# A change to a kernel

A Trainium2 kernel in raw Bass. Each change is traced through the code before it is run; then its result is given, and at the end why.

## The inputs

From the reference program:

~~~python
kernel_name = 'mk_conv_preact_d4_conv_nchw16_r4_758e38'
~~~

The reference program's inputs, by name, type and shape:

~~~text
x: float32 [8, 16, 128, 128]
L0_conv_weights: float32 [16, 16, 3, 3]
L0_conv_biases: float32 [16]
L2_conv_weight: float32 [16, 16, 3, 3]
L3_conv_K: float32 [3, 3, 16, 16]
~~~

## The kernel

This version passes the check below. Parts that the changes do not touch are left out, as marked.

~~~python
import concourse.bass as bass
import numpy as np
from concourse import mybir
from contextlib import ExitStack
B, C, H, W = 8, 16, 128, 128
G = 8
GC = C // G
EPS = 1e-5
TAPS = 3
WIN = 8
OUT_ROWS = WIN - TAPS + 1
NBLK = -(-H // OUT_ROWS)
LAST_ROW = H + 1 - WIN
OP = OUT_ROWS * C
FULL = (NBLK - 1) * OUT_ROWS
SPLIT_G = [(0, 4), (4, 4), (8, 4), (12, 4), (16, 4), (20, 2)]
NG = len(SPLIT_G)
WN = TAPS * OP
NMAT = 4
ROUNDS = C // (2 * NMAT)
NCHK = C // NMAT
STEPS = 5
# ... lines 23 to 35 left out
    row, ch = q // C, q % C
# ... lines 37 to 61 left out
def at(per, b, n=0):
    return b * per + n
# ... lines 64 to 67 left out
def build(nc, x, w0, b0, w2, w3, consts, y, rows_dram):
    f32, f32r = mybir.dt.float32, mybir.dt.float32r
    ALU, ACT, AX = mybir.AluOpType, mybir.ActivationFunctionType, mybir.AxisListType
    ctx = ExitStack()
    with ctx:
        def sb(name, shape, dt=f32):
            return ctx.enter_context(nc.sbuf_tensor(name, shape, dt))
        def pb(name, shape):
            return ctx.enter_context(nc.psum_tensor(name, shape, f32))
        def sem(name):
            return ctx.enter_context(nc.semaphore(name))
# ... lines 79 to 87 left out
        ones_mean = sb("ones_mean", [128, 128])
        ones_var = sb("ones_var", [128, 128])
# ... lines 90 to 96 left out
        class Conv:
            def __init__(self, name, weights, d=None):
# ... lines 99 to 112 left out
                self.s_sum = sem(f"sum_{name}_ready")
# ... lines 114 to 121 left out
                self.s_chain = sem(f"chain_{name}")
        class Lodger:
            def __init__(self, name, own, host):
                self.name, self.base = name, own.base
                self.win, self.d, self.out, self.w, self.scaled = host.win, host.d, host.out, host.w, host.scaled
                self.col = sb(f"col_{name}", [128, 16])
                self.mv = sb(f"mv_{name}", [128, 2, 2])
                self.bn = sb(f"bn_{name}", [128, NBLK // 3 + 1, 6])
                self.s_stat, self.s_sum, self.s_ve, self.s_sd = own.s_stat, own.s_sum, own.s_ve, own.s_sd
                self.s_fix, self.s_w, self.s_dh, self.s_dl = own.s_fix, own.s_w, own.s_dh, own.s_dl
                self.s_acc, self.s_out, self.s_chain = own.s_acc, own.s_out, own.s_chain
        cA, cC = Conv("A", w0), Conv("C", w2)
        cD = Conv("D", w3, cA.d)
        cA1 = Lodger("A1", cA, cC)
        s_pad = sem("pad_C_ready")
        bias = sb("bias", [OP, 1])
# ... lines 138 to 149 stand in the diff
        top = sb("top", [2 * C, 1])
        diag = sb("diag", [2 * C, 2 * C])
        norms = sb("norms", [128, C])
        scl = sb("scl", [128, 4, C])
        conv_ps = [pb(f"conv_ps{i}", [128, 4, W]) for i in range(2)]
        R_ps = [pb(f"R_ps{s}", [128, NMAT, 128]) for s in range(2)]
        V_ps = [pb(f"V_ps{s}", [128, NMAT, 128]) for s in range(2)]
        win_ps = pb("win_ps", [128, 512])
        row_ps = pb("row_ps", [128, 512])
# ... lines 159 to 162 left out
        sB_bn, sB_sum, sB_ve, sB_sd = (sem(f"rows_B_{n}") for n in ("stat", "sum", "var", "sqrt"))
        sC_bn, sC_sum, sC_ve, sC_sd = (sem(f"rows_C_{n}") for n in ("stat", "sum", "var", "sqrt"))
        s_chainB = sem("chain_B")
# ... lines 166 to 169 left out
        s_V0 = sem("V0_ready")
        s_abs = sem("abs_sums_ready")
        s_nT = sem("norms_transposed")
        s_dg = sem("diag_ready")
        s_nB = sem("norms_spread")
        s_sc = sem("scales_ready")
        s_V0s = sem("V0_scaled")
# ... lines 177 to 184 stand in the diff
        s_x2 = sem("x2_ready")
        s_ycol = sem("y_column_ready")
        s_y = sem("y_stored")
        s_yrow = sem("y_last_row_stored")
# ... lines 189 to 199 left out
        n_xs = NCHK + 2
# ... lines 201 to 220 left out
        def rows_from_windows(eng, b, g, done=s_x1, first=0):
            if g == first:
                wait(eng, s_keep, at(1, b))
                wait(eng, s_U, at(NCHK, b - 1, 2))
# ... lines 225 to 227 left out
            for k in range(k0, k0 + kn):
# ... lines 229 to 231 left out
                else:
                    first_row = FULL - (LAST_ROW + 1)
                    eng.dma_start(x1[FULL:H, :, :], out[first_row * C:OP, k, :]).then_inc(s_x1, 16)
        def store_x2(sp, b, ch):
            if ch == 0:
                wait(sp, cC.s_win, at(16 * n_x2, b))
            sp.wait_ge(s_x2, at(NCHK, b, ch + 1))
            cs = slice(NMAT * ch, NMAT * (ch + 1))
            sp.dma_start(rows_dram[1:H + 1, cs, :], x2[:, cs, :]).then_inc(s_xs, 16)
        def store_x2_edges(sp, b):
            sp.wait_ge(s_x2, at(NCHK, b, NCHK))
            sp.dma_start(rows_dram[0:1, :, :], x2[H - 1:H, :, :]).then_inc(s_xs, 16)
            sp.dma_start(rows_dram[H + 1:H + 2, :, :], x2[0:1, :, :]).then_inc(s_xs, 16)
# ... lines 245 to 309 left out
        class Chain:
            def __init__(self, eng, s, per, b, done=0):
                self.eng, self.s, self.per, self.b, self.n = eng, s, per, b, done
            def __call__(self, ins):
                self.n += 1
                ins.then_inc(self.s, 1)
                self.eng.wait_ge(self.s, at(self.per, self.b, self.n))
# ... lines 317 to 319 left out
        NWIN_1, NWIN_2, NWIN_3 = 3, 8, 5
        NWIN = NWIN_1 + NWIN_2 + NWIN_3 + 2
        def is_tail(c, b):
            return c is cD and isinstance(b, int) and b == B - 1
        def shares(dve, link, c, b, main, last):
            rows, j = (OP, 2) if is_tail(c, b) else (128, 0)
            link(dve.tensor_tensor(col(c, PART, rows=rows), last, share[0:rows, j + 1:j + 2], ALU.mult))
            dve.scalar_tensor_tensor(col(c, SUM, rows=rows), main, share[0:rows, j:j + 1],
                                     col(c, PART, rows=rows), ALU.mult, ALU.add).then_inc(c.s_stat, 1)
        def win_stats_1(dve, c, b, *parts):
            n, last = (n_x3 if c is cD else n_x), NBLK // 3
            tail = is_tail(c, b)
            rows, src = (OP, cC.out) if tail else (128, c.win)
            for part in parts:
                turn = b if c is cD or (isinstance(b, int) and b == 0) else b - 1
                if c is cA1 and part < 2:
                    dve.wait_ge(*((s_xsp1, 16 * n_xs_sp), (s_xpool1, 16 * n))[part])
                elif c is cA and part == 0:
                    dve.wait_ge(s_xsp, at(16 * n_xs_sp, turn, 16 * n_xs_sp))
                elif not tail and c is not cA1 and part == (1 if c is cA else 0):
                    dve.wait_ge(c.s_win, at(16 * n, turn, 16 * n))
                for j in (range(3), range(3, 6), range(6, last))[part]:
                    if tail:
                        dve.wait_ge(cC.s_out, at(NG, b, (3 * j + 2) // SPLIT_G[0][1] + 1))
                    dve.bn_stats(c.bn[0:rows, j, :], src[:, 3 * j:3 * j + 3, :])
                if part == 2:
                    link = Chain(dve, c.s_chain, NWIN, b)
                    link(dve.bn_stats(c.bn[0:rows, last, :], src[:, NBLK - 1, :]))
                    dve.memset(col(c, SPARE), 0.0)
                    dve.bn_aggr(c.mv[0:rows, 0, :], c.bn[0:rows, 0:last, :])
                    link(dve.bn_aggr(c.mv[0:rows, 1, :], c.bn[0:rows, last, :]))
                    shares(dve, link, c, b, c.mv[0:rows, 0, 0:1], c.mv[0:rows, 1, 0:1])
                    assert link.n == NWIN_1
        def win_stats_2(dve, c, b):
            link = Chain(dve, c.s_chain, NWIN, b, NWIN_1)
            rows = OP if is_tail(c, b) else 128
            dve.wait_ge(c.s_sum, at(2, b, 1))
            link(dve.tensor_copy(col(c, MEAN), win_ps[:, 0:1]))
            dev2 = col(c, DEV, 2, rows=rows)
            link(dve.tensor_scalar(dev2, c.mv[0:rows, :, 0], col(c, MEAN, rows=rows), None, ALU.subtract))
            link(dve.tensor_tensor(dev2, dev2, dev2, ALU.mult))
            link(dve.tensor_tensor(dev2, dev2, c.mv[0:rows, :, 1], ALU.add))
            shares(dve, link, c, b, col(c, DEV, rows=rows), col(c, DEV + 1, rows=rows))
            link(dve.tensor_scalar(col(c, ADD, 2), edge_drop, col(c, MEAN), None, ALU.mult))
            link(dve.tensor_scalar(col(c, NEG), col(c, MEAN), -1.0, None, ALU.mult))
            if is_tail(c, b):
                dve.wait_ge(s_tail[0], 16 * n_tail[0])
            first = dve.tensor_scalar(c.win[:, 0, :], c.win[:, 0, :], edge_keep[:, 0:1], col(c, ADD),
                                      ALU.mult, ALU.add)
            if is_tail(c, b):
                first.then_inc(s_first, 1)
            if c is not cD:
                link(dve.tensor_tensor(col(c, OUTB, rows=OP), col(c, MEAN, rows=OP), bias[:, :], ALU.add))
            else:
                link(dve.tensor_copy(col(c, OUTB), col(c, MEAN)))
            if is_tail(c, b):
                dve.wait_ge(s_first, 1)
                dve.memset(col(c, SPARE), 0.0).then_inc(c.s_fix, 1)
            else:
                last_window(dve, c).then_inc(c.s_fix, 1)
            assert link.n == NWIN_1 + NWIN_2
# ... lines 381 to 390 stand in the diff
            conv_weights(dve, Chain(dve, c.s_chain, NWIN, b, NWIN - 2), c, b, col(c, INV))
        def conv_weights(dve, link, c, b, inv):
            if c is not cA1:
                wait(dve, c.s_acc, at(NG, b))
            if c is cC and isinstance(b, int) and b == 0:
                dve.wait_ge(cA.s_acc, 2 * NG)
            link(dve.scalar_tensor_tensor(c.scaled[:, :], c.base[:, :], inv, residual, ALU.mult, ALU.add))
            link(dve.tensor_copy(c.w[:, 0, :], c.scaled[:, :]))
            dve.tensor_tensor(c.w[:, 1, :], c.scaled[:, :], c.w[:, 0, :].bitcast(f32), ALU.subtract)\
                .then_inc(c.s_w, 1)
        def low_parts(dve, c, b, g):
            k0, kn = SPLIT_G[g]
            dve.wait_ge(c.s_dh, at(NG, b, g + 1))
            dve.scalar_tensor_tensor(c.d[:, 1, k0:k0 + kn, 1:W + 1], c.win[:, k0:k0 + kn, :], col(c, MEAN),
                                     c.d[:, 0, k0:k0 + kn, 1:W + 1].bitcast(f32),
                                     ALU.subtract, ALU.subtract).then_inc(c.s_dl, 1)
        def high_parts(act, c, b, g):
            k0, kn = SPLIT_G[g]
            if c is cD:
                if isinstance(b, int) and b + 2 >= B:
                    act.wait_ge(cA.s_acc, at(NG, B))
                else:
                    act.wait_ge(cA.s_acc, at(NG, b + 2, g + 1))
            if is_tail(c, b) and g == 2:
                act.wait_ge(s_tail[1], 16 * n_tail[1])
            if is_tail(c, b) and g == 4:
                act.wait_ge(s_tail[2], 16 * n_tail[2])
            if is_tail(c, b) and g == 5:
                act.wait_ge(s_last, 1)
            if g == 0:
                act.wait_ge(c.s_fix, at(1, b, 1))
                if c is not cA1:
                    wait(act, c.s_acc, at(NG, b))
                if c is cC and isinstance(b, int) and b == 0:
                    act.wait_ge(cA.s_acc, 2 * NG)
                if c is cA:
                    wait(act, cD.s_acc, at(NG, b - 2))
                if c is cC:
                    act.wait_ge(c.s_win, at(16 * n_x2, b, 16 * n_x2))
            act.activation(c.d[:, 0, k0:k0 + kn, 1:W + 1], c.win[:, k0:k0 + kn, :], ACT.Identity,
                           bias=col(c, NEG)).then_inc(c.s_dh, 1)
        def win_mean(pe, c, b):
            rows = OP if is_tail(c, b) else 128
            pe.wait_ge(c.s_stat, at(2, b, 1))
            pe.matmul(win_ps[:, 0:1], same_group[0:rows, :], col(c, SUM, rows=rows), start=True, stop=True)\
                .then_inc(c.s_sum, 1)
        def win_var(pe, c, b):
            rows = OP if is_tail(c, b) else 128
            pe.wait_ge(c.s_stat, at(2, b, 2))
            pe.matmul(win_ps[:, 1:2], same_group[0:rows, :], col(c, SUM, rows=rows), start=True, stop=True)\
# ... lines 441 to 456 stand in the diff
                                   mean.unsqueeze(2).broadcast_to([128, G, 2]), ALU.subtract))
            link(dve.scalar_tensor_tensor(sq, d, float(GC * W // 2), d, ALU.mult, ALU.mult))
# ... lines 459 to 478 stand in the diff
            if g == 0:
                pe.wait_ge(c.s_w, at(1, b, 1))
            pe.wait_ge(c.s_dl, at(NG, b, g + 1))
            if c is cC:
                pe.wait_ge(s_pad, at(NG, b, g + 1))
            if beside and g < 2:
                pe.wait_ge(s_V0, at(NCHK, b + 1, 2 + g + 1))
            elif g >= 2:
                pe.wait_ge(c.s_out, at(NG, b, g - 1))
            elif prev is not None:
                pe.wait_ge(prev[0].s_out, at(NG, prev[1], NG - 1 + g))
            n = 0
            for dx in range(TAPS):
                for wp, dp in ((0, 0), (0, 1), (1, 0)):
                    ins = pe.matmul(conv_ps[g % 2][0:OP, 0:kn, :], c.w[:, wp, dx * OP:(dx + 1) * OP],
                                    c.d[:, dp, k0:k0 + kn, dx:dx + W], start=n == 0, stop=n == 8)
                    n += 1
            ins.then_inc(c.s_acc, 1)
        def conv_out(act, c, b, g):
            k0, kn = SPLIT_G[g]
            act.wait_ge(c.s_acc, at(NG, b, g + 1))
            if g == 0:
# ... lines 501 to 509 left out
                if c is cD:
                    wait(act, s_y, at(16 * n_y, b))
            wn = W - 1 if c is cD else W
            act.activation(c.out[:, k0:k0 + kn, 0:wn], conv_ps[g % 2][0:OP, 0:kn, 0:wn], ACT.Identity,
                           bias=col(c, OUTB, rows=OP)).then_inc(c.s_out, 1)
        def copy_column(pool, out, in_):
# ... lines 516 to 519 left out
            else:
                ones = ones.unsqueeze(2)
            return pool.tensor_tensor(out, in_, ones, ALU.mult)
        def y_column(pool, i):
# ... lines 524 to 537 stand in the diff
            if prev and nxt2:
                for g in SP_X:
                    load_x(sp, i + 2, g)
            store_x2(sp, i, 0)
# ... lines 542 to 549 left out
            for g in range(NG):
                load_x2(sp, i, g)
            if prev:
                store_y(sp, i - 1)
# ... lines 554 to 560 stand in the diff
            ins.then_inc(s_Gr, 1)
        def pe_norms(pe, b, prev, nxt):
            wait(pe, s_x2, at(NCHK, b))
            for ch in range(NCHK):
                if ch == NCHK - 1:
                    pe_gram(pe, b, 0)
                pe.wait_ge(s_DN, at(NCHK, b, ch + 1))
# ... lines 568 to 572 left out
                for m in range(NMAT):
                    ins = pe.transpose(T_ps[ch][:, m, :], DN[:, NMAT * ch + m, :], ident)
                ins.then_inc(s_T, 1)
            pe_gram(pe, b, 1)
            for g in range(NG):
                if nxt and prev and g == 1:
                    win_mean(pe, cA, b + 1)
                if prev:
                    conv_group(pe, cC, b - 1, g, None, True)
                if g == 2:
                    pe.wait_ge(s_abs, at(1, b, 1))
                    pe.transpose(row_ps[0:2 * C, 128:256], sums[:, :, :].rearrange("p a c -> p (a c)"), ident)\
                        .then_inc(s_nT, 1)
                if g == 3:
# ... lines 587 to 620 stand in the diff
                if prev and nxt and g == 2:
# ... lines 622 to 642 stand in the diff
            i = B - 1
            for g in range(NG):
                conv_group(pe, cC, i, g, (cD, i - 1))
            win_mean(pe, cD, i)
            win_var(pe, cD, i)
# ... lines 648 to 652 left out
        def act_norms(act, b, prev, nxt):
            for ch in range(NCHK):
                act.wait_ge(s_T, at(NCHK, b, ch + 1))
                act.activation(V[ch][:, :, :], T_ps[ch][:, :, :], ACT.Copy).then_inc(s_V0, 1)
            for g in range(NG):
                if prev and g < 2:
                    high_parts(act, cC, b - 1, 2 + 2 * g)
                    high_parts(act, cC, b - 1, 3 + 2 * g)
                if prev:
# ... lines 662 to 672 stand in the diff
            wait(act, s_xs, at(16 * n_xs, b))
            c1 = NMAT * NCHK // 2
# ... lines 675 to 705 stand in the diff
                if nxt and g == 0:
                    act_sqrt(act, sB_ve, sB_sd, tB[:, 3, :], tB[:, 2, :], i + 1)
                if g == 3:
                    act_sqrt(act, sC_ve, sC_sd, tC[:, 3, :], tC[:, 2, :], i)
            high_parts(act, cC, i, 0)
            high_parts(act, cC, i, 1)
        def act_end(act):
            i = B - 1
            for g in range(2, NG):
                high_parts(act, cC, i, g)
            for g in range(NG):
                conv_out(act, cC, i, g)
            win_sqrt(act, cD, i)
            for g in range(NG):
                high_parts(act, cD, i, g)
# ... lines 721 to 727 stand in the diff
            for ch in range(NCHK):
                dve.wait_ge(s_DN, at(NCHK, b, ch + 1))
                dve.tensor_reduce(sums[:, 0, NMAT * ch:NMAT * (ch + 1)], DN[:, NMAT * ch:NMAT * (ch + 1), :],
                                  AX.X, ALU.add, apply_absolute_value=True)
            if prev:
                low_parts(dve, cC, b - 1, 2)
                low_parts(dve, cC, b - 1, 3)
            for ch in range(NCHK):
                dve.wait_ge(s_V0, at(NCHK, b, ch + 1))
                ins = dve.tensor_reduce(sums[:, 1, NMAT * ch:NMAT * (ch + 1)], V[ch][:, :, :],
                                        AX.X, ALU.add, apply_absolute_value=True)
            ins.then_inc(s_abs, 1)
            if prev:
                low_parts(dve, cC, b - 1, 4)
                low_parts(dve, cC, b - 1, 5)
            dve.wait_ge(s_nT, at(1, b, 1))
            link(dve.tensor_reduce(top[:, :], row_ps[0:2 * C, 128:256], AX.X, ALU.max))
            dve.tensor_scalar(diag[:, :], ident[0:2 * C, 0:2 * C], top[:, :], None, ALU.mult)\
                .then_inc(s_dg, 1)
            if nxt and prev:
# ... lines 748 to 788 stand in the diff
                                  U[ch][:, :, :], ALU.add).then_inc(s_x2, 1)
        def dve_rows_C_mean(dve, link, b):
            row_stats_2(dve, link, sC_bn, sC_sum, tC, b)
            link(dve.tensor_tensor(pick[:, 0, :], tC[:, 0, :], onehot, ALU.mult))
            link(dve.tensor_reduce(col(cC, MEAN), pick[:, 0, :], AX.X, ALU.add))
            dve.tensor_scalar(col(cC, NEG), col(cC, MEAN), -1.0, None, ALU.mult).then_inc(cC.s_fix, 1)
            link(dve.tensor_copy(col(cC, OUTB), col(cC, MEAN)))
        def dve_rows_C_weights(dve, link, b):
            row_stats_4(dve, link, sC_sd, tC, b)
            link(dve.tensor_tensor(pick[:, 1, :], tC[:, 1, :], onehot, ALU.mult))
            link(dve.tensor_reduce(col(cC, INV), pick[:, 1, :], AX.X, ALU.add))
            conv_weights(dve, link, cC, b, col(cC, INV))
            assert link.n == perRC, link.n
        def dve_rows_B_end(dve, link, b):
            row_stats_4(dve, link, sB_sd, tB, b)
            link(dve.tensor_tensor(tB[:, 4, :], tB[:, 2, :], tB[:, 1, :], ALU.mult))
            assert link.n == NROW_B, link.n
        def stationary(dve, c, dy):
# ... lines 807 to 809 left out
            dve.tensor_tensor(
                tmp if dy else base,
                c.compact[:, dy, :, :].unsqueeze(2).broadcast_to([128, TAPS, OUT_ROWS, C]),
                tap_mask[:, dy, :].unsqueeze(1).unsqueeze(3).broadcast_to([128, TAPS, OUT_ROWS, C]),
                ALU.mult).then_inc(s_toep, 1)
            dve.wait_ge(s_toep, n)
            if dy:
                dve.tensor_tensor(base, base, tmp, ALU.add).then_inc(s_toep, 1)
                dve.wait_ge(s_toep, n + 1)
# ... lines 819 to 840 stand in the diff
            dve_R0(dve, i, 3)
            if prev and nxt:
                win_stats_2(dve, cD, i - 1)
            if nxt2:
                win_stats_1(dve, cA, i + 2, 0)
            if prev and nxt:
                win_stats_3(dve, cD, i - 1)
# ... lines 848 to 898 stand in the diff
            if nxt:
                dve_rows_B_end(dve, link_B, i + 1)
            dve_rows_C_weights(dve, link, i)
            low_parts(dve, cC, i, 0)
            low_parts(dve, cC, i, 1)
        def dve_end(dve):
            for g in range(2, NG):
                low_parts(dve, cC, B - 1, g)
            win_stats_1(dve, cD, B - 1, 0, 1, 2)
            win_stats_2(dve, cD, B - 1)
            win_stats_3(dve, cD, B - 1)
            win_weights(dve, cD, B - 1)
            for g in range(NG):
# ... lines 912 to 916 left out
                low_parts(dve, cD, B - 1, g)
        def pool_DN(pool, b):
            pool.wait_ge(sB_bn, at(2, b, 2))
            wait(pool, s_Gr, at(NCHK, b))
            for ch in range(NCHK):
                gs = slice(ch * NMAT // GC, (ch + 1) * NMAT // GC)
                pool.tensor_tensor(
                    DN[:, NMAT * ch:NMAT * (ch + 1), :].rearrange("p (g a) w -> p g (a w)", a=GC),
                    x1[:, NMAT * ch:NMAT * (ch + 1), :].rearrange("p (g a) w -> p g (a w)", a=GC),
                    tB[:, 0, gs].unsqueeze(2).broadcast_to([128, NMAT // GC, GC * W]),
                    ALU.subtract).then_inc(s_DN, 1)
        def pool_pads(pool, b, *groups):
            for g in groups:
                k0, kn = SPLIT_G[g]
                pool.wait_ge(cC.s_dl, at(NG, b, g + 1))
                d = cC.d[:, :, k0:k0 + kn, :]
# ... lines 933 to 944 stand in the diff
            for ch in range(NCHK):
                pool.wait_ge(s_sc, at(1, i, 1))
# ... lines 947 to 964 stand in the diff
        def cycles(eng, cycle):
            cycle(eng, 0, False, True, True)
            cycle(eng, 1, True, True, True)
# ... lines 968 to 971 left out
        def load_taps(sp, c):
            sp.dma_start(c.compact[:, :, :, :].rearrange("p y x c -> p (y x c)"),
                         bass.AP(tensor=c.weights.tensor, offset=c.weights.offset,
                                 ap=[[0, WIN], [TAPS * TAPS * C, C], [1, TAPS * TAPS * C]]))\
                .then_inc(s_wld if c is cA else s_wrest, 16)
# ... lines 977 to 999 left out
        def _(pool):
# ... lines 1001 to 1003 left out
            pool.memset(ones_mean[:, :], 1.0 / (GC * W)).then_inc(s_init, 1)
            pool.memset(ones_var[:, :], 1.0 / (GC * H * W)).then_inc(s_init, 1)
# ... lines 1006 to 1116 left out
~~~

## The check

Each version is built for the chip and then run in the instruction-level simulator with its race detector on. The run must end, and the outputs must be finite and agree with the reference within bounds. A version can fail by a data race, a semaphore race, a deadlock, NaN or inf, wrong values, a read of memory that it has not written, or a refusal by the build. The simulator fills memory that was never written with NaN and refuses most reads of bytes that still belong to an earlier tile.

## Change 1, to the kernel above

~~~diff
--- before.py
+++ after.py
@@ -138,12 +138,13 @@
         x1 = sb("x1", [H, C, W])
         x2 = sb("x2", [H, C, W])
         DN = sb("DN", [H, C, W])
-        st = sb("st", [128, G, 6])
-        dev = sb("dev", [128, 2, G * 2])
+        stB, stC = sb("stB", [128, G, 6]), sb("stC", [128, G, 6])
+        devB, devC = sb("devB", [128, 2, G * 2]), sb("devC", [128, 2, G * 2])
         tB = sb("tB", [128, 6, G])
         tC = sb("tC", [128, 6, G])
         pick = sb("pick", [128, 2, G])
-        R = [[sb(f"R{s}{j}", [128, NMAT, 128]) for j in range(2)] for s in range(2)]
+        E, X, XX, S, T0 = ([sb(f"{n}{s}", [128, NMAT, 128]) for s in range(2)]
+                           for n in ("E", "X", "XX", "S", "T"))
         V = [sb(f"V{ch}", [128, NMAT, 128]) for ch in range(NCHK)]
         U = [sb(f"U{ch}", [128, NMAT, 128]) for ch in range(NCHK)]
         sums = sb("sums", [128, 2, C])
@@ -177,8 +178,14 @@
         s_R0 = sem("R0_ready")
         s_Rp = sem("R_product")
         s_Vp = sem("V_product")
-        s_R = sem("R_ready")
+        s_R = sem("powers_copied")
+        s_TW = sem("T_copied")
         s_V = sem("V_ready")
+        s_pair = sem("x_plus_xx_ready")
+        s_S = sem("S_ready")
+        s_Y = sem("Y_ready")
+        s_W = sem("W_ready")
+        s_UT = sem("T_added")
         s_U = sem("U_ready")
         s_keep = sem("x1_kept")
         s_xs = sem("x2_stored")
@@ -381,10 +388,13 @@
         def last_window(dve, c):
             return dve.tensor_scalar(c.win[:, NBLK - 1, :], c.win[:, NBLK - 1, :], edge_keep[:, 1:2],
                                      col(c, ADD + 1), ALU.mult, ALU.add)
-        def win_stats_3(dve, c, b):
-            link = Chain(dve, c.s_chain, NWIN, b, NWIN_1 + NWIN_2)
+        def win_ve(dve, c, b):
             dve.wait_ge(c.s_sum, at(2, b, 2))
             dve.tensor_scalar(col(c, VE), win_ps[:, 1:2], EPS, None, ALU.add).then_inc(c.s_ve, 1)
+        def win_stats_3(dve, c, b, ve=True):
+            link = Chain(dve, c.s_chain, NWIN, b, NWIN_1 + NWIN_2)
+            if ve:
+                win_ve(dve, c, b)
             dve.wait_ge(c.s_sd, at(1, b, 1))
             newton(dve, link, col(c, INV), col(c, VE), col(c, SD), col(c, T1), col(c, T2))
         def win_weights(dve, c, b):
@@ -441,16 +451,18 @@
                 .then_inc(c.s_sum, 1)
         NROW = 4 + 5
         def row_stats_1(dve, rows, s_bn, half):
+            st = stB if s_bn is sB_bn else stC
             for g in range(half * G // 2, (half + 1) * G // 2):
                 ins = dve.bn_stats(st[:, g, :], rows[:, GC * g:GC * (g + 1), :])
             if half == 1:
                 ins.then_inc(s_bn, 1)
         def row_stats_2(dve, link, s_bn, s_sum, t, b):
+            st, dev, ps = row_tiles(s_bn)
             mean = t[:, 0, :]
             halves = st[:, :, :].rearrange("p g (a t) -> p (g a) t", t=3)
             dve.wait_ge(s_bn, at(2, b, 1))
             dve.wait_ge(s_sum, at(2, b, 1))
-            link(dve.tensor_reduce(mean, row_ps[:, 0:2 * G].rearrange("p (g a) -> p g a", a=2), AX.X, ALU.add))
+            link(dve.tensor_reduce(mean, ps[:, 0:2 * G].rearrange("p (g a) -> p g a", a=2), AX.X, ALU.add))
             d, sq = dev[:, 0, :], dev[:, 1, :]
             link(dve.tensor_tensor(d.rearrange("p (g a) -> p g a", a=2),
                                    halves[:, :, 1].rearrange("p (g a) -> p g a", a=2),
@@ -459,20 +471,25 @@
             dve.tensor_tensor(sq, sq, halves[:, :, 2], ALU.add).then_inc(s_bn, 1)
         def row_stats_3(dve, link, s_sum, s_ve, t, b):
             dve.wait_ge(s_sum, at(2, b, 2))
-            link(dve.tensor_reduce(t[:, 4, :], row_ps[:, 2 * G:4 * G].rearrange("p (g a) -> p g a", a=2),
+            ps = row_ps if s_sum is sB_sum else win_ps[:, 128:256]
+            link(dve.tensor_reduce(t[:, 4, :], ps[:, 2 * G:4 * G].rearrange("p (g a) -> p g a", a=2),
                                    AX.X, ALU.add))
             dve.tensor_scalar(t[:, 2, :], t[:, 4, :], EPS, None, ALU.add).then_inc(s_ve, 1)
         def row_stats_4(dve, link, s_sd, t, b):
             dve.wait_ge(s_sd, at(1, b, 1))
             newton(dve, link, t[:, 1, :], t[:, 2, :], t[:, 3, :], t[:, 4, :], t[:, 5, :])
+        def row_tiles(s_bn):
+            return (stB, devB, row_ps) if s_bn is sB_bn else (stC, devC, win_ps[:, 128:256])
         def row_mean(pe, s_bn, s_sum, b):
+            st, dev, ps = row_tiles(s_bn)
             pe.wait_ge(s_bn, at(2, b, 1))
-            pe.matmul(row_ps[:, 0:2 * G], ones_mean[:, :],
+            pe.matmul(ps[:, 0:2 * G], ones_mean[:, :],
                       st[:, :, :].rearrange("p g (a t) -> p (g a) t", t=3)[:, :, 1],
                       start=True, stop=True).then_inc(s_sum, 1)
         def row_var(pe, s_bn, s_sum, b):
+            st, dev, ps = row_tiles(s_bn)
             pe.wait_ge(s_bn, at(2, b, 2))
-            pe.matmul(row_ps[:, 2 * G:4 * G], ones_var[:, :], dev[:, 1, :], start=True, stop=True)\
+            pe.matmul(ps[:, 2 * G:4 * G], ones_var[:, :], dev[:, 1, :], start=True, stop=True)\
                 .then_inc(s_sum, 1)
         def conv_group(pe, c, b, g, prev, beside=False):
             k0, kn = SPLIT_G[g]
@@ -524,14 +541,13 @@
             pool.wait_ge(cC.s_out, at(NG, i, NG))
             wait(pool, s_y, at(16 * n_y, i))
             copy_column(pool, cD.out[:, :, W - 1:W], cC.out[:, :, W - 1:W]).then_inc(s_ycol, 1)
-        per_R = NCHK * (STEPS - 1)
-        per_V = NCHK * (STEPS - 1)
-        per_Vp = NCHK * STEPS
+        per_P = 4 * NCHK
         T_ps = [V_ps[0], V_ps[1], conv_ps[0], conv_ps[1]]
-        def n_R(r, k, s):
-            return 2 * (STEPS - 1) * r + 2 * k + s + 1
-        def n_Vp(r, k, s):
-            return 2 * STEPS * r + 2 * k + s + 1
+        P_X, P_XX, P_UU, P_P = 0, 1, 2, 3
+        V_V, V_U, V_T, V_Z = 0, 1, 2, 3
+        C_X, C_XX, C_U, C_UU = 0, 1, 2, 3
+        def nth(r, k, s):
+            return 8 * r + 2 * k + s + 1
         def sp_cycle(sp, i, prev, nxt, nxt2):
             if prev:
                 windows_from_windows(sp, i - 1)
@@ -554,7 +570,7 @@
         def pe_gram(pe, b, ch):
             s = ch % 2
             if ch >= 2:
-                pe.wait_ge(s_R, at(per_R, b, n_R(0, STEPS - 2, s)))
+                pe.wait_ge(s_W, at(NCHK, b, s + 1))
             for m in range(NMAT):
                 ins = pe.matmul(R_ps[s][:, m, :], DN[:, NMAT * ch + m, :], DN[:, NMAT * ch + m, :],
                                 start=True, stop=True)
@@ -587,34 +603,65 @@
                     pe.wait_ge(s_dg, at(1, b, 1))
                     pe.matmul(row_ps[:, 256:256 + 2 * C], ones_all[0:2 * C, :], diag[:, :],
                               start=True, stop=True).then_inc(s_nB, 1)
-        def pe_step(pe, b, r, k):
+        def mm4(pe, out, left, right):
+            for m in range(NMAT):
+                ins = pe.matmul(out[:, m, :], left[:, m, :], right[:, m, :], start=True, stop=True)
+            return ins
+        def pe_V(pe, b, r, s):
+            ch = 2 * r + s
+            pe.wait_ge(s_V0s, at(NCHK, b, ch + 1))
+            if r == 0:
+                pe.wait_ge(s_V0, at(NCHK, b, ch + 1))
+            else:
+                pe.wait_ge(s_x2, at(NCHK, b, ch - 1))
+            mm4(pe, V_ps[s], E[s], U[ch]).then_inc(s_Vp, 1)
+        def pe_T(pe, b, r, s):
+            ch = 2 * r + s
+            pe.wait_ge(s_S, at(NCHK, b, ch + 1))
+            mm4(pe, V_ps[s], S[s], V[ch]).then_inc(s_Vp, 1)
+        def pe_P(pe, b, r, s):
+            ch = 2 * r + s
+            pe.wait_ge(s_R, at(per_P, b, nth(r, C_UU, s)))
+            pe.wait_ge(s_Y, at(NCHK, b, ch + 1))
+            mm4(pe, R_ps[s], X[s], XX[s]).then_inc(s_Rp, 1)
+        def pe_Z(pe, b, r, s):
+            ch = 2 * r + s
+            pe.wait_ge(s_W, at(NCHK, b, ch + 1))
+            pe.wait_ge(s_TW, at(NCHK, b, ch + 1))
+            mm4(pe, V_ps[s], XX[s], T0[s]).then_inc(s_Vp, 1)
+        def pe_round(pe, b, r, beside=None):
             for s in range(2):
-                ch = 2 * r + s
-                Rk = R[s][(k + r) % 2]
-                if k == 0:
-                    pe.wait_ge(s_R0, at(NCHK, b, ch + 1))
-                    pe.wait_ge(s_V0, at(NCHK, b, ch + 1))
-                    if r > 0:
-                        pe.wait_ge(s_x2, at(NCHK, b, ch - 1))
-                else:
-                    pe.wait_ge(s_R, at(per_R, b, n_R(r, k - 1, s)))
-                if k < STEPS - 1:
-                    for m in range(NMAT):
-                        ins = pe.matmul(R_ps[s][:, m, :], Rk[:, m, :], Rk[:, m, :], start=True, stop=True)
-                    ins.then_inc(s_Rp, 1)
-                elif r + 1 < ROUNDS:
-                    pe_gram(pe, b, ch + 2)
-                if k > 0:
-                    pe.wait_ge(s_V, at(per_V, b, n_R(r, k - 1, s)))
-                for m in range(NMAT):
-                    ins = pe.matmul(V_ps[s][:, m, :], Rk[:, m, :], V[ch][:, m, :], start=True, stop=True)
-                ins.then_inc(s_Vp, 1)
+                pe.wait_ge(s_R0, at(NCHK, b, 2 * r + s + 1))
+                mm4(pe, R_ps[s], E[s], E[s]).then_inc(s_Rp, 1)
+            pe_V(pe, b, r, 0)
+            pe_V(pe, b, r, 1)
+            for s in range(2):
+                pe.wait_ge(s_R, at(per_P, b, nth(r, C_X, s)))
+                mm4(pe, R_ps[s], X[s], X[s]).then_inc(s_Rp, 1)
+            for s in range(2):
+                pe.wait_ge(s_R, at(per_P, b, nth(r, C_XX, s)))
+                pe.wait_ge(s_V, at(NCHK, b, 2 * r + s + 1))
+                mm4(pe, V_ps[s], X[s], XX[s]).then_inc(s_Vp, 1)
+            for s in range(2):
+                pe.wait_ge(s_R, at(per_P, b, nth(r, C_U, s)))
+                mm4(pe, R_ps[s], E[s], E[s]).then_inc(s_Rp, 1)
+            pe_T(pe, b, r, 0)
+            pe_P(pe, b, r, 0)
+            pe_P(pe, b, r, 1)
+            pe_T(pe, b, r, 1)
+            if beside:
+                beside()
+            pe_Z(pe, b, r, 0)
+            if r + 1 < ROUNDS:
+                pe_gram(pe, b, 2)
+            pe_Z(pe, b, r, 1)
+            if r + 1 < ROUNDS:
+                pe_gram(pe, b, 3)
         def pe_cycle(pe, i, prev, nxt, nxt2):
             pe_norms(pe, i, prev, nxt)
             if nxt and prev:
                 win_var(pe, cA, i + 1)
-            for k in range(STEPS):
-                pe_step(pe, i, 0, k)
+            pe_round(pe, i, 0)
             for g in range(NG):
                 if prev and nxt:
                     conv_group(pe, cA, i + 1, g, (cC, i - 1))
@@ -622,21 +669,19 @@
                     win_mean(pe, cD, i - 1)
                 if prev and nxt and g == 4:
                     win_var(pe, cD, i - 1)
-            for k in range(STEPS):
-                pe_step(pe, i, 1, k)
-                if not nxt and k == 0:
-                    win_mean(pe, cD, i - 1)
-                if not nxt and k == 1:
-                    win_var(pe, cD, i - 1)
-                if nxt and k == (3 if prev else 4):
+            def last_window_stats():
+                win_mean(pe, cD, i - 1)
+                win_var(pe, cD, i - 1)
+            pe_round(pe, i, 1, None if nxt else last_window_stats)
+            for g in range(NG):
+                if nxt and (g == 2 if prev else g == 0):
                     row_mean(pe, sB_bn, sB_sum, i + 1)
-            if nxt:
-                row_var(pe, sB_bn, sB_sum, i + 1)
-            for g in range(NG):
                 if prev:
                     conv_group(pe, cD, i - 1, g, (cA, i + 1) if nxt else (cC, i - 1))
                 if g == 2:
                     row_mean(pe, sC_bn, sC_sum, i)
+                if nxt and g == 3:
+                    row_var(pe, sB_bn, sB_sum, i + 1)
                 if g == 3:
                     row_var(pe, sC_bn, sC_sum, i)
         def pe_end(pe):
@@ -662,11 +707,19 @@
                     conv_out(act, cC, b - 1, g)
                 if nxt and prev and g >= 3:
                     high_parts(act, cA, b + 1, g - 3)
-        def act_step(act, b, r, k, s):
-            act.wait_ge(s_Rp, at(per_R, b, n_R(r, k, s)))
-            if k > 0:
-                act.wait_ge(s_Vp, at(per_Vp, b, n_Vp(r, k - 1, s)))
-            act.activation(R[s][(k + 1 + r) % 2][:, :, :], R_ps[s][:, :, :], ACT.Copy).then_inc(s_R, 1)
+        def act_power(act, b, r, k, s):
+            ch = 2 * r + s
+            if k == C_U:
+                act.wait_ge(s_Vp, at(per_P, b, nth(r, V_U, s)))
+                act.activation(E[s][:, :, :], V_ps[s][:, :, :], ACT.Copy).then_inc(s_R, 1)
+            else:
+                act.wait_ge(s_Rp, at(per_P, b, nth(r, (P_X, P_XX, None, P_UU)[k], s)))
+                if k == C_UU:
+                    act.wait_ge(s_pair, at(NCHK, b, ch + 1))
+                act.activation((X, XX, None, X)[k][s][:, :, :], R_ps[s][:, :, :], ACT.Copy).then_inc(s_R, 1)
+        def act_T(act, b, r, s):
+            act.wait_ge(s_Vp, at(per_P, b, nth(r, V_T, s)))
+            act.activation(T0[s][:, :, :], V_ps[s][:, :, :], ACT.Copy).then_inc(s_TW, 1)
         def win_sqrt(act, c, b):
             act_sqrt(act, c.s_ve, c.s_sd, col(c, SD), col(c, VE), b)
         def keep_x1(act, b):
@@ -675,31 +728,40 @@
             act.activation(x2[:, c1:C, :], x1[:, c1:C, :], ACT.Copy).then_inc(s_keep, 1)
         def act_cycle(act, i, prev, nxt, nxt2):
             act_norms(act, i, prev, nxt)
-            for k in range(STEPS - 1):
-                act_step(act, i, 0, k, 0)
-                act_step(act, i, 0, k, 1)
+            for k in range(4):
+                act_power(act, i, 0, k, 0)
+                act_power(act, i, 0, k, 1)
                 if nxt and prev and k == 0:
                     win_sqrt(act, cA, i + 1)
                     high_parts(act, cA, i + 1, 3)
-                if nxt and prev and k == 1:
-                    high_parts(act, cA, i + 1, 4)
-                    high_parts(act, cA, i + 1, 5)
-                if k == 2:
-                    keep_x1(act, i)
+            keep_x1(act, i)
+            act_T(act, i, 0, 0)
+            if nxt and prev:
+                high_parts(act, cA, i + 1, 4)
+            act_T(act, i, 0, 1)
+            if nxt and prev:
+                high_parts(act, cA, i + 1, 5)
             for g in range(NG):
                 if nxt and prev:
                     conv_out(act, cA, i + 1, g)
                 if nxt and prev and g == 4:
                     win_sqrt(act, cD, i - 1)
-            for k in range(STEPS - 1):
-                act_step(act, i, 1, k, 0)
-                act_step(act, i, 1, k, 1)
-                if prev:
-                    if k == 2 and not nxt:
-                        win_sqrt(act, cD, i - 1)
-                    if k >= 1:
-                        high_parts(act, cD, i - 1, 2 * k - 2)
-                        high_parts(act, cD, i - 1, 2 * k - 1)
+            for k in range(4):
+                act_power(act, i, 1, k, 0)
+                act_power(act, i, 1, k, 1)
+                if prev and nxt and k == 0:
+                    high_parts(act, cD, i - 1, 0)
+            if prev and nxt:
+                high_parts(act, cD, i - 1, 1)
+            act_T(act, i, 1, 0)
+            if prev and nxt:
+                high_parts(act, cD, i - 1, 2)
+            act_T(act, i, 1, 1)
+            if prev and not nxt:
+                win_sqrt(act, cD, i - 1)
+            for g in range(NG):
+                if prev and (g > 2 or not nxt):
+                    high_parts(act, cD, i - 1, g)
             for g in range(NG):
                 if prev:
                     conv_out(act, cD, i - 1, g)
@@ -721,7 +783,7 @@
             for g in range(NG):
                 conv_out(act, cD, i, g)
         NROW_B = NROW + 1
-        perB = NROW_B + 5
+        perB = NROW_B + 4
         perRC = NROW + 7
         def dve_norms(dve, b, prev, nxt):
             link = Chain(dve, s_chainB, perB, b, NROW_B)
@@ -748,41 +810,41 @@
                 win_stats_2(dve, cA, b + 1)
             dve.wait_ge(s_nB, at(1, b, 1))
             link(dve.tensor_copy(norms[:, :], row_ps[:, 256:256 + C]))
-            link(dve.tensor_tensor(scl[:, 0, :], norms[:, :], row_ps[:, 256 + C:256 + 2 * C], ALU.mult))
+            link(dve.scalar_tensor_tensor(scl[:, 0, :], norms[:, :], -1.0, row_ps[:, 256 + C:256 + 2 * C],
+                                          ALU.mult, ALU.mult))
             link(dve.reciprocal(scl[:, 1, :], scl[:, 0, :]))
             dve_R0(dve, b, 0)
-            link(dve.tensor_tensor(scl[:, 2, :].rearrange("p (g a) -> p g a", a=GC),
-                                   scl[:, 1, :].rearrange("p (g a) -> p g a", a=GC),
-                                   tB[:, 4, :].unsqueeze(2).broadcast_to([128, G, GC]), ALU.mult))
-            dve.tensor_scalar(scl[:, 3, :], scl[:, 2, :], -1.0, None, ALU.mult).then_inc(s_sc, 1)
+            dve.scalar_tensor_tensor(scl[:, 2, :].rearrange("p (g a) -> p g a", a=GC),
+                                     scl[:, 1, :].rearrange("p (g a) -> p g a", a=GC), -1.0,
+                                     tB[:, 4, :].unsqueeze(2).broadcast_to([128, G, GC]),
+                                     ALU.mult, ALU.mult).then_inc(s_sc, 1)
             dve_R0(dve, b, 1)
         def dve_R0(dve, b, ch):
             s = ch % 2
             dve.wait_ge(s_Gr, at(NCHK, b, ch + 1))
-            if ch >= 2:
-                dve.wait_ge(s_Vp, at(per_Vp, b, n_Vp(0, STEPS - 2, s)))
             for m in range(NMAT):
-                ins = dve.scalar_tensor_tensor(R[s][ch // 2][:, m, :], R_ps[s][:, m, :],
+                ins = dve.scalar_tensor_tensor(E[s][:, m, :], R_ps[s][:, m, :],
                                                scl[:, 1, NMAT * ch + m:NMAT * ch + m + 1], ident,
-                                               ALU.mult, ALU.subtract)
+                                               ALU.mult, ALU.add)
             ins.then_inc(s_R0, 1)
         def dve_step(dve, b, r, k, s):
             ch = 2 * r + s
-            dve.wait_ge(s_Vp, at(per_Vp, b, n_Vp(r, k, s)))
             if k == 0:
-                dve.wait_ge(s_V0s, at(NCHK, b, ch + 1))
-                if ch == 0:
-                    dve.wait_ge(s_sc, at(1, b, 1))
-                for m in range(NMAT):
-                    ins = dve.scalar_tensor_tensor(V[ch][:, m, :], V_ps[s][:, m, :],
-                                                   scl[:, 3, NMAT * ch + m:NMAT * ch + m + 1],
-                                                   U[ch][:, m, :], ALU.mult, ALU.add)
-                ins.then_inc(s_V, 1)
-            elif k < STEPS - 1:
-                dve.wait_ge(s_V, at(per_V, b, n_R(r, k - 1, s)))
-                dve.tensor_tensor(V[ch][:, :, :], V_ps[s][:, :, :], V[ch][:, :, :], ALU.add).then_inc(s_V, 1)
+                dve.wait_ge(s_Vp, at(per_P, b, nth(r, V_V, s)))
+                dve.tensor_tensor(V[ch][:, :, :], V_ps[s][:, :, :], U[ch][:, :, :], ALU.add).then_inc(s_V, 1)
+            elif k == 1:
+                dve.wait_ge(s_pair, at(NCHK, b, ch + 1))
+                dve.wait_ge(s_R, at(per_P, b, nth(r, C_U, s)))
+                dve.tensor_tensor(S[s][:, :, :], V_ps[s][:, :, :], S[s][:, :, :], ALU.add).then_inc(s_S, 1)
+            elif k == 2:
+                dve.wait_ge(s_R, at(per_P, b, nth(r, C_UU, s)))
+                dve.tensor_tensor(XX[s][:, :, :], R_ps[s][:, :, :], E[s][:, :, :], ALU.add).then_inc(s_Y, 1)
+            elif k == 3:
+                dve.wait_ge(s_Rp, at(per_P, b, nth(r, P_P, s)))
+                dve.tensor_tensor(XX[s][:, :, :], R_ps[s][:, :, :], XX[s][:, :, :], ALU.add).then_inc(s_W, 1)
             else:
-                dve.wait_ge(s_U, at(NCHK, b, ch + 1))
+                dve.wait_ge(s_Vp, at(per_P, b, nth(r, V_Z, s)))
+                dve.wait_ge(s_UT, at(NCHK, b, ch + 1))
                 if ch == 0:
                     wait(dve, s_xs, at(16 * n_xs, b))
                 dve.tensor_tensor(x2[:, NMAT * ch:NMAT * (ch + 1), :], V_ps[s][:, :, :],
@@ -819,22 +881,25 @@
         def dve_cycle(dve, i, prev, nxt, nxt2):
             dve_norms(dve, i, prev, nxt)
             if nxt and prev:
+                win_ve(dve, cA, i + 1)
                 low_parts(dve, cA, i + 1, 0)
                 low_parts(dve, cA, i + 1, 1)
+                win_stats_3(dve, cA, i + 1, False)
             for k in range(STEPS):
                 for s in range(2):
                     dve_step(dve, i, 0, k, s)
                     if not prev and 1 <= k < 1 + TAPS:
                         step = 2 * (k - 1) + s
                         stationary(dve, (cC, cD)[step // TAPS], step % TAPS)
-                    if nxt and (k, s) == (0, 1) and prev:
-                        win_stats_3(dve, cA, i + 1)
-                    if nxt and (k, s) == (1, 0) and prev:
-                        win_weights(dve, cA, i + 1)
-                    if nxt and prev and (1, 1) <= (k, s) <= (3, 0):
-                        low_parts(dve, cA, i + 1, 2 * k + s - 1)
-                    if prev and (k, s) == (3, 1):
-                        win_stats_1(dve, cD, i - 1, 0)
+                    if nxt and prev:
+                        if (k, s) == (0, 1):
+                            win_weights(dve, cA, i + 1)
+                        if (k, s) in ((2, 1), (3, 1)):
+                            low_parts(dve, cA, i + 1, k)
+                        if k == 4:
+                            low_parts(dve, cA, i + 1, 4 + s)
+            if prev:
+                win_stats_1(dve, cD, i - 1, 0)
             if prev and nxt:
                 win_stats_1(dve, cD, i - 1, 1, 2)
             dve_R0(dve, i, 2)
@@ -848,51 +913,51 @@
                 win_weights(dve, cD, i - 1)
             if not nxt:
                 win_stats_1(dve, cD, i - 1, 1, 2)
+            if nxt2:
+                win_stats_1(dve, cA, i + 2, 1)
             for k in range(STEPS):
                 for s in range(2):
                     dve_step(dve, i, 1, k, s)
-                    if nxt2 and (k, s) in ((0, 1), (1, 0)):
-                        win_stats_1(dve, cA, i + 2, 1 + k)
-                    if not prev and (k, s) == (3, 0):
+                    if nxt2 and (k, s) == (0, 1):
+                        win_stats_1(dve, cA, i + 2, 2)
+                    if not prev and (k, s) == (3, 1):
                         dve.wait_ge(s_x1, x1_moved(i + 2))
                         dve.wait_ge(s_x1_pool, 2 * 16 * n_x1_pool)
                         row_stats_1(dve, x1, sB_bn, 0)
-                    if not prev and (k, s) == (3, 1):
+                    if not prev and (k, s) == (4, 0):
                         row_stats_1(dve, x1, sB_bn, 1)
                     if prev and nxt and (k, s) == (1, 1):
                         dve.wait_ge(s_x1, x1_moved(i + 2))
                         row_stats_1(dve, x1, sB_bn, 0)
-                    if prev and nxt and (k, s) == (2, 0):
-                        row_stats_1(dve, x1, sB_bn, 1)
-                    if not nxt and (k, s) == (1, 0):
-                        win_stats_2(dve, cD, i - 1)
-                    if not nxt and (k, s) == (2, 1):
-                        win_stats_3(dve, cD, i - 1)
-                    if not nxt and (k, s) == (3, 0):
-                        win_weights(dve, cD, i - 1)
-                    if prev and (k, s) == (2, 1):
+                    if prev and nxt and (k, s) == (2, 1):
                         low_parts(dve, cD, i - 1, 0)
                     if prev and nxt and (k, s) == (3, 1):
-                        link_B = Chain(dve, s_chainB, perB, i + 1)
-                        row_stats_2(dve, link_B, sB_bn, sB_sum, tB, i + 1)
-                    if prev and (k, s) == (3, 1):
                         low_parts(dve, cD, i - 1, 1)
-                    if prev and (k, s) == (4, 0):
-                        low_parts(dve, cD, i - 1, 2)
-            if not prev:
+                    if prev and nxt and (k, s) == (4, 0):
+                        row_stats_1(dve, x1, sB_bn, 1)
+                    if not nxt and (k, s) == (3, 1):
+                        win_stats_2(dve, cD, i - 1)
+                    if not nxt and (k, s) == (4, 0):
+                        win_stats_3(dve, cD, i - 1)
+            if prev and not nxt:
+                win_weights(dve, cD, i - 1)
+                low_parts(dve, cD, i - 1, 0)
+                low_parts(dve, cD, i - 1, 1)
+            dve.wait_ge(s_x2, at(NCHK, i, NCHK))
+            row_stats_1(dve, x2, sC_bn, 0)
+            if prev:
+                low_parts(dve, cD, i - 1, 2)
+            row_stats_1(dve, x2, sC_bn, 1)
+            if nxt:
                 link_B = Chain(dve, s_chainB, perB, i + 1)
                 row_stats_2(dve, link_B, sB_bn, sB_sum, tB, i + 1)
-                dve.wait_ge(sB_bn, at(2, i + 1, 2))
-            dve.wait_ge(s_x2, at(NCHK, i, NCHK))
-            row_stats_1(dve, x2, sC_bn, 0)
-            if nxt:
-                row_stats_3(dve, link_B, sB_sum, sB_ve, tB, i + 1)
-            row_stats_1(dve, x2, sC_bn, 1)
             if prev:
                 low_parts(dve, cD, i - 1, 3)
                 low_parts(dve, cD, i - 1, 4)
             link = Chain(dve, s_chainC, perRC, i)
             dve_rows_C_mean(dve, link, i)
+            if nxt:
+                row_stats_3(dve, link_B, sB_sum, sB_ve, tB, i + 1)
             if prev:
                 low_parts(dve, cD, i - 1, 5)
             row_stats_3(dve, link, sC_sum, sC_ve, tC, i)
@@ -933,12 +998,20 @@
                 copy_column(pool, d[:, :, :, 0:1], d[:, :, :, W:W + 1].bitcast(f32))
                 copy_column(pool, d[:, :, :, W + 1:W + 2], d[:, :, :, 1:2].bitcast(f32)).then_inc(s_pad, 1)
         def pool_add(pool, b, ch):
-            pool.wait_ge(s_V, at(per_V, b, n_R(ch // 2, STEPS - 2, ch % 2)))
+            pool.wait_ge(s_V, at(NCHK, b, ch + 1))
             if ch == 2:
                 pool.wait_ge(s_keep, at(1, b, 1))
             kept = x1 if ch < 2 else x2
             pool.tensor_tensor(U[ch][:, :, :], V[ch][:, :, :], kept[:, NMAT * ch:NMAT * (ch + 1), :],
                                ALU.add).then_inc(s_U, 1)
+        def pool_T(pool, b, ch):
+            pool.wait_ge(s_TW, at(NCHK, b, ch + 1))
+            pool.wait_ge(s_U, at(NCHK, b, ch + 1))
+            pool.tensor_tensor(U[ch][:, :, :], U[ch][:, :, :], T0[ch % 2][:, :, :], ALU.add).then_inc(s_UT, 1)
+        def pool_pair(pool, b, ch):
+            r, s = ch // 2, ch % 2
+            pool.wait_ge(s_R, at(per_P, b, nth(r, C_XX, s)))
+            pool.tensor_tensor(S[s][:, :, :], X[s][:, :, :], XX[s][:, :, :], ALU.add).then_inc(s_pair, 1)
         def pool_cycle(pool, i, prev, nxt, nxt2):
             if prev:
                 pool_pads(pool, i - 1, 2, 3, 4, 5)
@@ -947,18 +1020,26 @@
                 pool.tensor_tensor(U[ch][:, :, :], V[ch][:, :, :],
                                    scl[:, 2, NMAT * ch:NMAT * (ch + 1)].unsqueeze(2)
                                    .broadcast_to([128, NMAT, 128]), ALU.mult).then_inc(s_V0s, 1)
+            pool_pair(pool, i, 0)
+            pool_pair(pool, i, 1)
             if prev:
                 y_column(pool, i - 1)
             pool_add(pool, i, 0)
             pool_add(pool, i, 1)
+            pool_T(pool, i, 0)
+            pool_T(pool, i, 1)
             if not prev:
                 for g in POOL_ROWS:
                     rows_from_windows(pool, i + 1, g, s_x1_pool, POOL_ROWS[0])
             elif nxt2:
                 for g in POOL_X:
                     load_x(pool, i + 2, g)
+            pool_pair(pool, i, 2)
+            pool_pair(pool, i, 3)
             pool_add(pool, i, 2)
             pool_add(pool, i, 3)
+            pool_T(pool, i, 2)
+            pool_T(pool, i, 3)
             if nxt:
                 pool_DN(pool, i + 1)
             pool_pads(pool, i, 0, 1)
~~~

### Trace

1. Hunks in order.
   - Buffers: `st`/`dev` split into B and C copies. `R` is replaced by `E, X, XX, S, T0`.
   - Semaphores: `s_TW, s_pair, s_S, s_Y, s_W, s_UT` are added.
   - `win_ve` is split out of `win_stats_3`.
   - Row statistics of C move to `win_ps[:, 128:256]`.
   - Counts: `per_P = 16`, `nth = 8r+2k+s+1`.
   - `pe_gram` waits on `s_W`.
   - PE round is rewritten. `row_mean`/`row_var` of B move into the last conv loop.
   - ACT gets `act_power` and `act_T`, and `high_parts` of cD are re-spread.
   - `perB` becomes `NROW_B + 4`. `scl` signs change, and `dve_R0`/`dve_step` are rewritten.
   - DVE's cycle is re-ordered; Pool gains `pool_T` and `pool_pair`.

2. Does the algebra hold? `scl[:,1]` is now -1/n, so E = I - G/n.
   - V = EU + U, X = E^2, XX = E^4, and X·XX = E^6 goes back into `E`.
   - X becomes E^12, S = E^2+E^4+E^6, Y = E^12+E^6.
   - P = E^12·Y, so W = E^6+E^12+E^18+E^24.
   - V covers powers 0-1, T = SV covers 2-7, and Z = WT covers 8-31.
   - The sum is powers 0 to 31, which is also what five doubling factors give. `scl[:,2]` = tB4/n is positive as before. Values are sound.

3. Do the counts match? For r=0, `s_Vp`: V 1,2; U 3,4; T 5,6 (`pe_T` 0 before `pe_T` 1); Z 7,8. `s_Rp`: X 1,2; XX 3,4; UU 5,6; P 7,8. `s_R`: four values of k times two of s give 1 to 8. Round 1 adds 8, so 16 per cycle equals `per_P`. `perB`: the removed link is the former `scl[:,2]` one, leaving copy, product, reciprocal and the `top` reduction, which is 4. Agreed.

4. Can ACT and DVE meet in one bank, V_ps[s] holding U? ACT copies on `V_U`, and DVE k=1 waits `s_R` at `C_U`, so DVE reads after ACT. `pe_T` then waits `s_S`. For R_ps[s] with UU, DVE k=2 waits `C_UU`, and `pe_P` waits `s_Y`. The Trainium skill's PSUM page makes even two readers of one bank a collision; these waits keep them apart.

5. Overwrites.
   - X by ACT at `C_UU`: Pool's reader is covered by `s_pair`, PE's readers by `s_Rp` at `P_UU`, which is later in PE order (the TensorE page says matmuls complete in order).
   - XX by DVE k=2: after `C_UU`, so after `s_pair` and V_U.
   - E by `dve_R0` for ch=2: `s_Gr` 3 comes from a gram issued after UU.
   - T0 in round 1: `pe_T` needs `s_S` from DVE, which has already waited `s_UT` in round 0's k=4.
   - U in `pool_add`: `s_V` follows both readers. No gap appears.

6. Does C's use of `win_ps` collide with the next `win_mean(pe, cA, b + 1)`? That sits at g=1 of `pe_norms`, after `conv_group(pe, cC, b - 1, 0, ...)`, which waits `c.s_w`. DVE raises that in `dve_rows_C_weights`, after reading C's variance. Ordered.

7. Does the last cycle hang in `last_window_stats`? `win_var` needs `s_stat` 2 from `win_stats_2` at DVE (3,1). That step needs only `P_P` s=1, which PE issued before `beside()`. DVE (4,0) then gets its Z. It closes.

8. The cA path: `win_ve` precedes `low_parts` 0 and 1, ACT reaches `win_sqrt(cA)` after power k=0, and DVE then meets `s_sd`. No cycle there.

9. The end of cycle i=1 (prev and nxt true). Does B's moved variance still fit ACT's order? PE's loop runs, per g: row_mean B (g=2), `conv_group(pe, cD, i - 1, g, ...)`, row_mean C (g=2), `if nxt and g == 3: row_var(pe, sB_bn, sB_sum, i + 1)`. In trip g=3 the convolution is issued before `row_var`.
   - `conv_group` g=3 has `beside` False and runs `pe.wait_ge(c.s_out, at(NG, b, g - 1))`. With b=0 that is `cD.s_out >= 2`.
   - The second increment of `cD.s_out` for that image is `conv_out(act, cD, i - 1, 1)`.

10. On ACT the closing loop is unchanged: trip g=0 is `conv_out(act, cD, i - 1, 0)` followed by `if nxt and g == 0: act_sqrt(act, sB_ve, sB_sd, tB[:, 3, :], tB[:, 2, :], i + 1)`. Only then comes `conv_out` g=1. The body of `act_sqrt` is left out; it is handed `sB_ve` and reads `tB[:, 2, :]`, the bytes whose write raises `sB_ve`, so its wait on that count is the reading the call shows.

11. Who raises `sB_ve` for image 2? `row_stats_3(dve, link_B, sB_sum, sB_ve, tB, i + 1)`, which begins `dve.wait_ge(s_sum, at(2, b, 2))`. The second `sB_sum` increment is `row_var` B, standing on PE behind conv g=3.
    - ACT waits for DVE's `sB_ve`.
    - DVE waits for PE's `sB_sum` 2.
    - PE waits at conv g=3 for `cD.s_out` 2.
    - ACT's `conv_out` g=1 stands behind its own wait.
    
    The circle is closed.

12. Could another increment break it? Conv g=0 and g=1 pass, and g=2 needs `s_out` 1, which ACT's trip g=0 gives. So row_mean C goes out, DVE finishes `dve_rows_C_mean` and stops in `row_stats_3` B. No other `conv_out` for cD of that image exists, and no other `row_var` B. Before the change `row_var` B stood ahead of the whole conv loop, so the ACT order was harmless then.

13. Does cycle 0 escape? There `prev` is False, no conv is issued, so `row_var` B at g=3 follows row_mean at g=0 freely. The first hang is therefore in cycle 1. C's own square root, at ACT g=3, is harmless: conv g=5 needs `s_out` 4, which trip g=3 supplies before it.

14. Weighing: the new power scheme is ordered and its arithmetic holds. The wait circle of ACT, DVE and PE in cycle 1 depends on no timing and is met on every schedule, before any output can be compared. The forecast is a deadlock.

Verdict before the run: it deadlocks (chance of passing: 4 in 100).

### Result

The version deadlocked.

~~~text
DeadlockException: Deadlock detected!
simulate(): machine quiescent with 53 timeline(s) still parked — deadlock:
  core 0 I-1495: parked on SemWait { wait: SyncWait { sync_type: semaphore, id: 150, ant_name: Some("rows_B_var"), wait_mode: sem_ge_imm, wait_value: Some(3), wait_reg: None }, receive_overhead_ns: 8 }
  core 0 I-249: parked on SemWait { wait: SyncWait { sync_type: semaphore, id: 140, ant_name: Some("out_D_ready"), wait_mode: sem_ge_imm, wait_value: Some(2), wait_reg: None }, receive_overhead_ns: 0 }
  core 0 I-2738: parked on SemWait { wait: SyncWait { sync_type: semaphore, id: 149, ant_name: Some("rows_B_sum"), wait_mode: sem_ge_imm, wait_value: Some(6), wait_reg: None }, receive_overhead_ns: 7 }
[cut]
~~~

## Trying a fix

Step 11 found this circle: ACT at `rows_B_var` >= 3, DVE at `rows_B_sum` >= 6 and PE at `out_D_ready` >= 2. The moved `row_var` behind `conv_group` g=3 set it off; a repair must issue it ahead of that convolution, leaving ACT's order alone.

~~~diff
--- before.py
+++ after.py
@@ -677,10 +677,10 @@
                 if nxt and (g == 2 if prev else g == 0):
                     row_mean(pe, sB_bn, sB_sum, i + 1)
+                if nxt and g == 3:
+                    row_var(pe, sB_bn, sB_sum, i + 1)
                 if prev:
                     conv_group(pe, cD, i - 1, g, (cA, i + 1) if nxt else (cC, i - 1))
                 if g == 2:
                     row_mean(pe, sC_bn, sC_sum, i)
-                if nxt and g == 3:
-                    row_var(pe, sB_bn, sB_sum, i + 1)
                 if g == 3:
                     row_var(pe, sC_bn, sC_sum, i)
~~~

Before conv g=3, PE has issued both row means, so DVE can finish `row_stats_2` of B and release `row_var`. Its result frees `row_stats_3`, ACT's square root, `conv_out` g=1 and then conv g=3. C's variance still follows that convolution and its square root stands at ACT g=3. No count changes. The remaining risk is a fault in the later or last cycles that the hang hid, or in left-out waits of the loads. Chance of passing: 84 in 100.

The patched version passed the check.

The run confirms that with B's `row_var` ahead of `conv_group` g=3 the circle is open in every cycle and no hidden fault shows; the patched version was not run on a chip. The patch cures the fault. It does not give up conv g=3 running before `sB_bn` has its second increment for image i + 1 (a count of 6 for image 2): that convolution's `s_dl` wait is met by `low_parts` 3, which DVE issues after that increment's instruction. The cause's "must issue it ahead of that convolution" is too strong: ACT's square root placed after `conv_out` g=1 would open the circle too.

## Why change 1 failed

The deciding order comes from the code: an engine's instructions issue in the order written, so a wait holds back everything after it. In the passing kernel `row_var` for B preceded the conv loop, so the same ACT line was harmless.

A chip would hang too (not run): the Trainium skill's hang page names unsatisfiable semaphore waits as a cause, and no timing frees this circle.

The trace in hindsight. Steps 9 to 12 decided it. One step is inexact: step 7 says the DVE step (3,1) "needs only `P_P` s=1". `win_stats_2` also has `dve.wait_ge(c.s_sum, at(2, b, 1))`, fed by `win_mean`, the first call of `last_window_stats`, so its conclusion stands. Step 10 rested on the left-out body of `act_sqrt`; the parked `rows_B_var` wait bears out its reading. The patched version's pass clears the rest of the rewrite, in the simulator, of races, wrong values and other hangs.

To carry over. When an instruction that raises a semaphore is moved to a later place on one engine's queue, re-check every wait for its result on the other queues, and whether anything it now stands behind needs work held back by such a wait: here a wait for its result stood ahead of the very `conv_out` that the moved matmul's predecessor needed.
